# A change to a kernel

A Trainium2 kernel in raw Bass. Each change is traced through the code before it is run; then its result is given, and at the end why.

## The kernel

This version passes the check below. Parts that the changes do not touch are left out, as marked.

~~~python
from contextlib import ExitStack
import numpy as np
import concourse.bass as bass
from concourse import mybir
F32 = mybir.dt.float32
F16 = mybir.dt.float16
ALU = mybir.AluOpType
ACT = mybir.ActivationFunctionType
AX = mybir.AxisListType
P = 128
C, H, W = 32, 256, 256
HW = H * W
GROUP = 2
NG = C // GROUP
M0, M1 = 16, 32
R = P // C
NKH = M1 // R
EPS = 1e-5
N_GROUP = GROUP * HW
CH = 8
NCH = C // CH
BLOCKS = H // R + 1
STEPS = H // R // 2
PER = 8
W2 = W + 2
W3 = W + 4
SHIFT = 2
# ... lines 28 to 59 left out
def four_convolutions(nc, B, x, w0r, w0i, coeff_r, coeff_i, proj_t, w3_t, bias3, w5_t,
                      dft_real, dft_imag, rows, cols, same_group, own_group, pick, column0, centre, y):
    spectrum = nc.dram_tensor("spectrum_dram", (B, 2, M1, C, 2, M1), F32, kind="Internal").ap()
    keep = ExitStack()
    with keep:
        def sb(name, shape, dt=F32, at=keep):
            return at.enter_context(nc.sbuf_tensor(name, shape, dt))
        def sem(name, at=keep):
            return at.enter_context(nc.semaphore(name))
        bank = [keep.enter_context(nc.psum_tensor(f"bank{n}", [P, 512], F32)) for n in range(8)]
# ... lines 70 to 90 left out
def analysis(nc, B, x, dft_real, dft_imag, spec, records, bank):
    own = ExitStack()
    with own:
        def sb(name, shape, dt=F32):
            return own.enter_context(nc.sbuf_tensor(name, shape, dt))
        def sem(name):
            return own.enter_context(nc.semaphore(name))
# ... lines 98 to 101 left out
        tables_loaded = sem("tables_loaded")
# ... lines 103 to 110 left out
        def _(sp):
            sp.dma_start(t_real[:], dft_real).then_inc(tables_loaded, 16)
            sp.dma_start(t_imag[:], dft_imag).then_inc(tables_loaded, 16)
            with sp.Fori(0, B) as b:
                for k in range(NCH):
                    sp.wait_ge(rows_done, b * NCH + (k + 1))
                    sp.wait_ge(stats_done, b * NCH + (k + 1))
                    for h in range(2):
                        src = x[b, CH * k:CH * (k + 1), P * h:P * (h + 1), :].rearrange("c y x -> y c x")
                        sp.dma_start(tile[k][:, h], src).then_inc(chunk_loaded[k], 16)
        @block.tensor
        def _(pe):
            pe.sem_inc(rows_done, NCH)
            pe.sem_inc(cols_done, 1)
            pe.wait_ge(tables_loaded, 32)
            with pe.Fori(0, B) as b:
                for k in range(NCH):
                    pe.wait_ge(chunk_loaded[k], b * 32 + 32)
                    pe.wait_ge(rows_copied, b * NCH + (k + 1))
                    for c in range(CH):
                        for xh in range(2):
                            out = bank[2 * (k % 2) + xh][:, 2 * M1 * c:2 * M1 * (c + 1)]
                            for yh in range(2):
                                last = nc.tensor.matmul(out, tile[k][:, yh, c, P * xh:P * (xh + 1)], t_real[:, yh, :],
                                                        start=(yh == 0), stop=(yh == 1))
                    last.then_inc(rows_done, 1)
                pe.wait_ge(rows_copied, b * NCH + (2 + NCH))
                pe.wait_ge(cols_copied, b + 1)
                for g in range(NKH):
                    out = bank[4][:, 2 * M1 * g:2 * M1 * (g + 1)]
                    for n, (xh, part) in enumerate([(0, 0), (0, 1), (1, 0), (1, 1)]):
                        last = nc.tensor.matmul(out, half_dft[:, xh, part, R * g:R * (g + 1), :],
                                                (t_real, t_imag)[part][:, xh, :], start=(n == 0), stop=(n == 3))
                last.then_inc(cols_done, 1)
        @block.scalar
        def _(act):
            act.sem_inc(rows_copied, 2)
            act.sem_inc(cols_copied, 1)
            with act.Fori(0, B) as b:
                act.wait_ge(cols_done, b + 1)
                for k in range(NCH):
                    act.wait_ge(rows_done, b * NCH + (NCH + k + 1))
                    for xh in range(2):
                        last = nc.scalar.activation(
                            half_dft[:, xh, :, :, CH * k:CH * (k + 1)].rearrange("p r f c -> p c (r f)"),
                            bank[2 * (k % 2) + xh][:, :].rearrange("p (c f) -> p c f", c=CH), ACT.Copy)
                    last.then_inc(rows_copied, 1)
                act.wait_ge(cols_done, b + 2)
                nc.scalar.activation(spec[:, b, :, :, :].rearrange("p g r f -> p (g r f)"), bank[4][:, :],
                                     ACT.Copy).then_inc(cols_copied, 1)
        @block.vector
        def _(dve):
            dve.sem_inc(stats_done, NCH)
            with dve.Fori(0, B) as b:
                for k in range(NCH):
                    dve.wait_ge(chunk_loaded[k], b * 32 + 32)
                    for g in range(CH // GROUP):
                        for h in range(2):
                            n = 2 * (h * NG + k * CH // GROUP + g)
                            last = nc.vector.bn_stats(
                                records[:, b, n:n + 2, :].rearrange("p n t -> p (n t)"),
                                tile[k][:, h, GROUP * g:GROUP * (g + 1), :].rearrange("p c x -> p (c x)"))
                    last.then_inc(stats_done, 1)
def mixing(nc, B, w0r, w0i, coeff_r, coeff_i, proj_t, w3_t, bias3, w5_t, same_group, own_group, pick, column0,
# ... lines 175 to 177 left out
    with own:
        def sb(name, shape, dt=F32):
            return own.enter_context(nc.sbuf_tensor(name, shape, dt))
        def sem(name):
            return own.enter_context(nc.semaphore(name))
        HF = M1 // 2
        HALVES = 2 * NKH
# ... lines 185 to 192 left out
        low = scaled[0]
# ... lines 194 to 210 left out
        DC = slice(0, C)
        tables_loaded = sem("mix_tables_loaded")
# ... lines 213 to 242 left out
        def taps(n):
            for blk in range(2):
                for rin in range(R):
                    for rout in range(R):
                        d = R * blk + rin - rout
                        if 0 <= d < n:
                            yield rin, blk, rout, d if n == TAPS3 else n - 1 - d
        N_TAPS = sum(1 for t in (TAPS3, TAPS5) for _ in taps(t))
        N_TABLES = 9 + R
        block = own.enter_context(nc.Block())
        @block.sync
        def _(sp):
            for dst, src in ((group_sum[:], same_group), (pick_sb[:], pick), (own_group_sb[:], own_group),
                             (column0_sb[:], column0.rearrange("p g r -> p (g r)")), (centre_sb[:], centre)):
                sp.dma_start(dst, src).then_inc(tables_loaded, 16)
            for part in range(2):
                sp.dma_start(proj[C * part:C * (part + 1), :], proj_t).then_inc(tables_loaded, 16)
                sp.dma_start(w0[C * part:C * (part + 1)], (w0r, w0i)[part]).then_inc(tables_loaded, 16)
            for r in range(R):
                sp.dma_start(bias_sb[C * r:C * (r + 1), :], bias3).then_inc(tables_loaded, 16)
            sp.wait_ge(toeplitz_cleared, 2)
            for dst, src, n in ((t3, w3_t, TAPS3), (t5, w5_t, TAPS5)):
                for rin, blk, rout, tap in taps(n):
                    sp.dma_start(dst[C * rin:C * (rin + 1), blk, :, C * rout:C * (rout + 1)],
                                 src[:, tap, :, :]).then_inc(toeplitz_loaded, 16)
            for g in range(NKH):
                if g >= 1:
                    sp.wait_ge(coeff_turned, g)
                for part in range(2):
                    sp.dma_start(coeff_in[C * part:C * (part + 1)],
                                 (coeff_r, coeff_i)[part][:, :, R * g:R * (g + 1), :]).then_inc(coeff_loaded, 16)
            sp.wait_ge(delta_ready, 1)
            for part, src in enumerate((delta, spec)):
                if part:
                    sp.wait_ge(turned_real, 1)
                    sp.wait_ge(turned_imag, 1)
                for b in range(B):
                    sp.dma_start(spectrum[b, part].rearrange("(g q) c r f -> (q c) g (r f)", q=R),
                                 src[:, b].rearrange("p g r f -> p g (r f)")).then_inc(written, 16)
            sp.wait_ge(written, 16 * 2 * B)
        @block.tensor
        def _(pe):
            pe.wait_ge(tables_loaded, 16 * N_TABLES)
            pe.wait_ge(cleared, 1)
            pe.wait_ge(squares_ready, 1)
# ... lines 288 to 309 left out
            nc.tensor.matmul(bank[0][:, 0:2 * B], group_sum[:], ends[:].rearrange("p k b -> p (k b)"),
                             start=True, stop=True).then_inc(ends_summed, 1)
            def combine(n):
                g, half = n // 2, n % 2
# ... lines 314 to 342 left out
            nc.tensor.matmul(bank[0][:, 0:2 * B], group_sum[:], ends[:].rearrange("p k b -> p (k b)"),
                             start=True, stop=True).then_inc(ends_summed, 1)
        @block.gpsimd
        def _(pool):
            nc.gpsimd.memset(t3[:], 0.0).then_inc(toeplitz_cleared, 1)
            nc.gpsimd.memset(t5[:], 0.0).then_inc(toeplitz_cleared, 1)
            nc.gpsimd.memset(ones[:], 1.0 / (4 * P)).then_inc(cleared, 1)
            def turn(g):
                pool.wait_ge(coeff_loaded, 32 * (g + 1))
                if g >= 1:
                    pool.wait_ge(combined, 2 * g)
                nc.gpsimd.tensor_copy(coeff[:].rearrange("p f q c -> p c q f"), coeff_in[:]).then_inc(coeff_turned, 1)
            turn(0)
            pool.wait_ge(layer0_done, 1)
            for n in range(2):
                nc.gpsimd.memset(diagonal[n], 0.0).then_inc(cleared, 1)
            pool.wait_ge(toeplitz_loaded, 16 * N_TAPS)
            pool.wait_ge(tables_loaded, 16 * N_TABLES)
            for t, w, c, n in ((t3, w3, w3_centre, CENTRE3), (t5, w5, w5_centre, CENTRE5)):
                nc.gpsimd.tensor_copy(w[:, 0], t[:]).then_inc(toeplitz_split, 1)
                nc.gpsimd.tensor_copy(c[:], t[:, :, n, :]).then_inc(toeplitz_split, 1)
            pool.wait_ge(toeplitz_split, 4)
            for t, w in ((t3, w3), (t5, w5)):
                nc.gpsimd.tensor_tensor(w[:, 1], t[:], w[:, 0], ALU.subtract).then_inc(toeplitz_split, 1)
            for n in range(HALVES):
                if n % 2 == 0 and n // 2 + 1 < NKH:
                    turn(n // 2 + 1)
                pool.wait_ge(mixed_ready, n + 1)
                for dst in (spec, delta):
                    part = dst[:, :, n // 2, :, HF * (n % 2):HF * (n % 2 + 1)]
                    nc.gpsimd.tensor_tensor(part, part, mixed[n % 2][:], ALU.add).then_inc(mixed_added, 1)
        @block.scalar
        def _(act):
            def energies(k):
                act.wait_ge(centred, k + 1)
                for b in range(B):
                    if B * k + b:
                        act.wait_ge(energy_ready, B * k + b)
                    nc.scalar.activation(junk[:], spec[:, b].rearrange("p g r f -> p (g r f)"), ACT.Square,
                                         accum_out=energy[:, k, b:b + 1]).then_inc(energy_ready, 1)
            def root(k, out):
                act.wait_ge(variance_ready, k + 1)
                nc.scalar.activation(out[:], var[:], ACT.Sqrt, bias=eps[:]).then_inc(root_ready, 1)
            root(0, std)
            energies(0)
            act.wait_ge(low_summed, 1)
            nc.scalar.activation(low_s[:].rearrange("p f r b -> p (f r b)"), bank[1][0:2 * C, 0:M0 * 2 * B],
                                 ACT.Copy).then_inc(low_copied, 1)
            energies(1)
            root(1, std)
            act.wait_ge(cleared, 3)
            for n in range(HALVES):
                act.wait_ge(combined, n + 1)
                if n >= 2:
                    act.wait_ge(product_done, n - 1)
                for q in range(R):
                    rows_q = slice(C * q, C * (q + 1))
                    last = nc.scalar.activation(diagonal[n % 2][rows_q, 0, :, rows_q],
                                                bank[4 + 2 * (n % 2)][rows_q, :].rearrange("p (f o) -> p f o", o=C),
                                                ACT.Copy)
                last.then_inc(diagonal_real, 1)
            energies(2)
            root(2, std2)
            act.wait_ge(delta_ready, 1)
            nc.scalar.activation(spec[:, :, :, 1, :].rearrange("p b g f -> p (b g) f"),
                                 delta[:, :, :, 0, :].rearrange("p b g f -> p (b g) f"), ACT.Copy,
                                 scale=-1.0).then_inc(turned_imag, 1)
        @block.vector
        def _(dve):
            chain = [0]
            def link(ins):
                chain[0] += 1
                ins.then_inc(dve_step, 1)
                dve.wait_ge(dve_step, chain[0])
            def put(out, a, b, op):
                link(nc.vector.tensor_tensor(out, a, b, op))
            def scale(out, a, k, op=ALU.mult):
                link(nc.vector.tensor_scalar(out, a, k, None, op))
            def axpy(out, a, k, b):
                link(nc.vector.scalar_tensor_tensor(out, a, k, b, ALU.mult, ALU.add))
            def over_images(t, n):
                return t[:, :, None].to_broadcast([P, B, n])
# ... lines 425 to 430 left out
            axpy(moment2[:], rec_var, 1.0 / W, moment2[:])
            dve.sem_inc(squares_ready, 1)
            dve.wait_ge(moments_summed, 1)
            dve.wait_ge(tables_loaded, 16 * N_TABLES)
            put(masked[:], bank[0][:, 0:2 * B * NG].rearrange("p (k g) -> p k g", g=NG),
                own_group_sb[:, None, :].to_broadcast([P, 2 * B, NG]), ALU.mult)
# ... lines 437 to 439 left out
            put(var[:], q0, tmp[:], ALU.subtract)
            dve.sem_inc(variance_ready, 1)
            axpy(spec_dc, m0[DC], -float(HW), spec_dc)
            dve.sem_inc(centred, 1)
            link(nc.vector.tensor_copy(dc0[DC], spec_dc))
            link(nc.vector.tensor_copy(total[:], m0))
            dve.wait_ge(root_ready, 1)
            link(nc.vector.reciprocal(rstd[:], std[:]))
            g_low = [spec[:, :, g, :, 0:M0] for g in range(M0 // R)]
            low0, low1 = low[:, 0, :, :, 0:M0], low[:, 1, :, :, 0:M0]
            put(low0, g_low[0], g_low[1], ALU.add)
            for g in g_low[2:]:
# ... lines 452 to 455 left out
            link(nc.vector.tensor_copy(low1[:, :, 1, :], low0[:, :, 0, :]))
            dve.sem_inc(low_ready, 1)
            dve.wait_ge(layer0_done, 1)
            dve.wait_ge(energy_ready, B)
# ... lines 460 to 465 left out
            for g in range(M0 // R):
                put(g_low[g], g_low[g], delta[:, :, g, :, 0:M0], ALU.add)
            dve.sem_inc(centred, 1)
            link(nc.vector.tensor_copy(dc1[DC], spec_dc))
            def change(k, dc_old2, dc_old, dc_new):
# ... lines 471 to 476 left out
                link(nc.vector.tensor_copy(ends[DC, 1], dc_new))
                dve.sem_inc(ends_ready, 1)
                dve.wait_ge(ends_summed, k)
                scale(mean[:], bank[0][:, B:2 * B], 1.0 / N_GROUP)
                axpy(var[:], bank[0][:, 0:B], 1.0 / HW / N_GROUP, var[:])
                put(tmp[:], mean[:], mean[:], ALU.mult)
                put(var[:], var[:], tmp[:], ALU.subtract)
                dve.sem_inc(variance_ready, 1)
                put(total[:], total[:], mean[:], ALU.add)
            change(1, dc0[DC], dc0[DC], dc1[DC])
# ... lines 487 to 490 left out
            def normalise(g):
                if g >= 2:
                    dve.wait_ge(product_done, 2 * (g - 1))
                s = scaled[g % 2]
                put(s[:, 0].rearrange("p b r f -> p b (r f)"), spec[:, :, g].rearrange("p b r f -> p b (r f)"),
                    over_images(rstd, 2 * M1), ALU.mult)
                scale(s[:, 1, :, 0, :], s[:, 0, :, 1, :], -1.0)
                link(nc.vector.tensor_copy(s[:, 1, :, 1, :], s[:, 0, :, 0, :]))
                dve.sem_inc(scaled_ready, 1)
            def lay_out(n):
                dve.wait_ge(combined, n + 1)
                if n >= 2:
                    dve.wait_ge(product_done, n - 1)
                for q in range(R):
                    rows_q = slice(C * q, C * (q + 1))
                    last = nc.vector.tensor_copy(diagonal[n % 2][rows_q, 1, :, rows_q],
                                                 bank[5 + 2 * (n % 2)][rows_q, :].rearrange("p (f o) -> p f o", o=C))
                last.then_inc(diagonal_imag, 1)
# ... lines 509 to 511 left out
            for n in range(HALVES):
                if n % 2 == 0 and n // 2 + 1 < NKH:
                    normalise(n // 2 + 1)
                if n + 1 < HALVES:
# ... lines 516 to 521 left out
                if n % 2 == 0:
                    column = mixed[n % 2][:, :, :, 0]
                    put(column, column, column0_sb[:, None, n:n + 2].to_broadcast([P, B, 2]), ALU.mult)
                dve.sem_inc(mixed_ready, 1)
            dve.wait_ge(mixed_added, 2 * HALVES)
            dve.sem_inc(centred, 1)
            change(2, dc1[DC], dc1c[DC], spec_dc)
            dve.wait_ge(root_ready, 3)
# ... lines 530 to 532 left out
            scale(delta[DC, :, 0, 0, 0], delta[DC, :, 0, 0, 0], 0.5)
            dve.sem_inc(delta_ready, 1)
            nc.vector.tensor_copy(spec[:, :, :, 0, :].rearrange("p b g f -> p (b g) f"),
                                  delta[:, :, :, 1, :].rearrange("p b g f -> p (b g) f")).then_inc(turned_real, 1)
            dve.wait_ge(toeplitz_loaded, 16 * N_TAPS)
            link(nc.vector.tensor_reduce(w5_sum[:], t5[:].rearrange("p k t m -> p m (k t)"), AX.X, ALU.add))
def spatial(nc, B, x, rows, cols, spectrum, y, bank, std2, rstd2, bias2, group_sum, centre_sb, w3, w5, w3_centre,
            w5_centre, w5_sum, eps):
    own = ExitStack()
    with own:
        def sb(name, shape, dt=F32):
            return own.enter_context(nc.sbuf_tensor(name, shape, dt))
        def sem(name):
            return own.enter_context(nc.semaphore(name))
        RING = 2 * PER
        CHUNK = RING // 2
        CHUNKS = (BLOCKS - 1) // CHUNK
        PAIRS = STEPS // 2
        x0 = sb("x0", [P, RING, W])
        x2 = sb("x2", [P, 2, W])
        n2 = sb("n2", [P, BLOCKS, 2, W2], F16)
        x3 = sb("x3", [P, BLOCKS + SHIFT, W3])
        n3 = x3[:].bitcast(F16).rearrange("p j (h w) -> p j h w", h=2)
        x4 = [sb(f"x4_{n}", [P, 4, W]) for n in range(2)]
        wave = sb("wave", [P, H + R, C], F16)
        image_spec = sb("image_spec", [2 * M1, C, 2 * M1])
        rows_sb = sb("rows_sb", [2 * M1, H])
        cols_sb = sb("cols_sb", [P, 2, W], F16)
        records3 = sb("records3", [P, BLOCKS, 6])
        moments3 = sb("moments3", [P, 3])
        centre3, centre5 = sb("centre3", [P, 2, P]), sb("centre5", [P, 2, P])
        stats3 = sb("stats3", [P, 2])
        var3, std3, rstd3, shift3, const4 = (sb(n, [P, 1]) for n in ("var3", "std3", "rstd3", "shift3", "const4"))
        std2_b, rstd2_b, bias2_b = (sb(n, [P, 1]) for n in ("std2_b", "rstd2_b", "bias2_b"))
        tables_loaded = sem("tables_loaded")
        edges_cleared = sem("edges_cleared")
        spec_loaded = sem("spec_loaded")
# ... lines 570 to 573 left out
        synth_done = sem("synth_done")
        x2_ready = sem("x2_ready")
        n2_high = sem("n2_high")
        n2_low = sem("n2_low")
        image_ready = sem("image_ready")
        conv3_done = sem("conv3_done")
        x3_ready = sem("x3_ready")
        x3_recorded = sem("x3_recorded")
        columns_done = sem("columns_done")
        rows_done = sem("rows_done")
        stat_step = sem("stat_step")
        moments_ready = sem("moments_ready")
        moments_summed = sem("moments_summed")
        var3_ready = sem("var3_ready")
        std3_ready = sem("std3_ready")
        rstd3_ready = sem("rstd3_ready")
        const_summed = sem("const_summed")
        const4_ready = sem("const4_ready")
        w5_ready = sem("w5_ready")
        n3_high = sem("n3_high")
        n3_low = sem("n3_low")
        conv5_done = sem("conv5_done")
        x4_ready = sem("x4_ready")
        x4_stored = [sem(f"x4_stored{n}") for n in range(2)]
        S1 = STEPS + 1
        x_rows = x.rearrange("b c (j r) w -> b r c j w", r=R)
        y_rows = y.rearrange("b c (j r) w -> b r c j w", r=R)
        def n_blocks(tail):
            return 1 if tail else 2
        block = own.enter_context(nc.Block())
        @block.sync
        def _(sp):
            sp.dma_start(rows_sb[:], rows).then_inc(tables_loaded, 16)
            sp.dma_start(cols_sb[:], cols).then_inc(tables_loaded, 16)
            for n in range(2):
                sp.dma_start(x4[n][:, 0, 0:2 * M1], cols.bitcast(F32)[:, 0, 0:2 * M1]).then_inc(x4_stored[n], 16)
            sp.wait_ge(edges_cleared, 4)
            with sp.Fori(0, B) as b:
                sp.wait_ge(wave_summed, b * 8 + 1)
                sp.dma_start(image_spec[:].rearrange("p c f -> p (c f)"),
                             spectrum[b].rearrange("s k c r f -> (s k) (c r f)")).then_inc(spec_loaded, 16)
                for k in range(CHUNKS + 1):
                    sp.wait_ge(x2_ready, b * S1 + (1 + (max(0, CHUNK // 2 * (k - 1)) if k >= 2 else 0)))
                    at = CHUNK * k % RING
                    for r in range(R):
                        back = 1 if r < 2 else 0
                        j0, j1 = max(CHUNK * k, back), min(CHUNK * (k + 1), H // R + back)
                        if j0 >= j1:
                            continue
                        sp.dma_start(x0[C * r:C * (r + 1), at + j0 - CHUNK * k:at + j1 - CHUNK * k, :],
                                     x_rows[b, (r + 2) % R, :, j0 - back:j1 - back, :]).then_inc(x0_loaded[k % 2], 16)
        half_total = [sum(16 * (R if k < CHUNKS else 2) for k in range(h, CHUNKS + 1, 2)) for h in range(2)]
        @block.tensor
        def _(pe):
            def row_dft(b):
                pe.wait_ge(spec_loaded, b * 16 + 16)
                for t in range(C // 4):
                    if t == 0:
                        pe.wait_ge(x2_ready, b * S1 + 1)
                    if t >= 2:
                        pe.wait_ge(wave_high, b * 8 + (t - 1))
                        pe.wait_ge(wave_low, b * 8 + (t - 1))
                    for n in range(2):
                        c = 4 * t + 2 * n
                        last = nc.tensor.matmul(bank[4 + t % 2][:, H * n:H * (n + 1)],
                                                image_spec[:, c:c + 2, :].rearrange("p c f -> p (c f)"), rows_sb[:],
                                                start=True, stop=True)
                    last.then_inc(wave_summed, 1)
            def synth(b, s, parity, tail=False):
                for n in range(n_blocks(tail)):
                    out = bank[4 + parity][:, W * n:W * (n + 1)]
                    lhs = wave[:, bass.ds(s * (2 * R) + R * n, R), :].rearrange("p r c -> p (r c)")
                    for part in range(2):
                        last = nc.tensor.matmul(out, lhs, cols_sb[:, part, :], start=(part == 0), stop=(part == 1))
                last.then_inc(synth_done, 1)
            def synth_wait(b, s, first):
                if first:
                    pe.wait_ge(wave_high, b * 8 + 8)
                    pe.wait_ge(wave_low, b * 8 + 8)
                else:
                    pe.wait_ge(x2_ready, b * S1 + s)
            def conv(taps, src, w, out, s, nb, blocks, columns, lead):
                todo = [(wh, xh, blk, t) for wh, xh in ((0, 0), (1, 0), (0, 1)) for blk in range(blocks)
                        for t in range(taps)]
                for n, (wh, xh, blk, t) in enumerate(todo):
                    at = columns(t)
                    last = nc.tensor.matmul(out[:, 0:W * nb], w[:, wh, blk, t, :],
                                            src[:, bass.ds(s * 2 + blk, nb), xh, at:at + W],
                                            start=(n == 0), stop=(n == len(todo) - 1))
                return last
            def conv3(b):
                pe.wait_ge(image_ready, b * 3 + 3)
                pe.wait_ge(n2_low, b * S1 + S1)
                pe.wait_ge(tables_loaded, 32)
                with pe.Fori(0, STEPS // 2) as i:
                    for u in range(2):
                        pe.wait_ge(x3_ready, b * S1 + i * 2 + (2 if u == 0 else 2))
                        conv(TAPS3, n2, w3, bank[u], i * 2 + u, 2, 2, lambda t: t, 0).then_inc(conv3_done, 1)
                pe.wait_ge(x3_ready, b * S1 + (STEPS + 1))
                conv(TAPS3, n2, w3, bank[0], STEPS, 1, 1, lambda t: t, 0).then_inc(conv3_done, 1)
            def moments(b):
                pe.wait_ge(moments_ready, b + 1)
                nc.tensor.matmul(bank[6][:, 0:2], group_sum[:], moments3[:, 0:2], start=True,
                                 stop=True).then_inc(moments_summed, 1)
            def constant(b):
                pe.wait_ge(rstd3_ready, b + 1)
                nc.tensor.matmul(bank[7][:, 0:1], w5_sum[:], shift3[:], start=True, stop=True).then_inc(const_summed, 1)
            def conv5_step(b, s, u):
                pe.wait_ge(n3_low, b * S1 + (s + 3))
                pe.wait_ge(x4_ready, b * STEPS + (s + 1))
                conv(TAPS5, n3, w5, bank[2 + u % 2], s, 2, 2, lambda t: TAPS5 - 1 - t, 0).then_inc(conv5_done, 1)
            def conv5(b, with_next):
                pe.wait_ge(w5_ready, b + 1)
                if with_next:
                    synth_wait(b + 1, 0, True)
                    synth(b + 1, 0, 0)
                last_body = STEPS // PER - 1
                def body(i, tail):
                    for u in range(PER):
                        s = i * PER + u
                        if with_next:
                            t = tail and u == PER - 1
                            synth_wait(b + 1, s + 1, False)
                            synth(b + 1, s + 1, (u + 1) % 2, tail=t)
                        conv5_step(b, s, u)
                with pe.Fori(0, last_body) as i:
                    body(i, False)
                body(last_body, True)
            pe.wait_ge(tables_loaded, 32)
            pe.sem_inc(wave_summed, 1)
            pe.wait_ge(edges_cleared, 4)
            row_dft(0)
            synth_wait(0, 0, True)
            synth(0, 0, 0)
            with pe.Fori(0, STEPS // 2 - 1) as i:
                for u in range(2):
                    synth_wait(0, i * 2 + (u + 1), False)
                    synth(0, i * 2 + (u + 1), (u + 1) % 2)
            synth_wait(0, STEPS - 1, False)
            synth(0, STEPS - 1, 1)
            synth_wait(0, STEPS, False)
            synth(0, STEPS, 0, tail=True)
            with pe.Fori(0, B - 1) as b:
                conv3(b)
                row_dft(b + 1)
                moments(b)
                constant(b)
                conv5(b, True)
            conv3(B - 1)
            moments(B - 1)
            constant(B - 1)
            conv5(B - 1, False)
        @block.gpsimd
        def _(pool):
            def reflect(b, j0, count, done):
                pool.wait_ge(x3_ready, b * S1 + done)
                pool.wait_ge(tables_loaded, 32)
                for to, at in ((0, 2), (W + 1, W - 1), (W + 2, W - 2), (W + 3, 3)):
                    last = nc.gpsimd.tensor_copy(x3[:, bass.ds(j0, count), to:to + 1],
                                                 x3[:, bass.ds(j0, count), at:at + 1])
                last.then_inc(columns_done, 1)
            nc.gpsimd.memset(n2[:, :, :, 0:1], 0.0).then_inc(edges_cleared, 1)
            nc.gpsimd.memset(n2[:, :, :, W + 1:W + 2], 0.0).then_inc(edges_cleared, 1)
            nc.gpsimd.memset(wave[:], 0.0).then_inc(edges_cleared, 1)
            nc.gpsimd.memset(x0[:], 0.0).then_inc(edges_cleared, 1)
            with pool.Fori(0, B) as b:
                with pool.Fori(0, CHUNKS) as k:
                    reflect(b, k * CHUNK + SHIFT, CHUNK, k * (CHUNK // 2) + (CHUNK // 2 + 2))
                reflect(b, BLOCKS - 1 + SHIFT, 1, S1 + 2)
        @block.scalar
        def _(act):
            def wave_parts(b):
                for t in range(C // 4):
                    act.wait_ge(wave_summed, b * 8 + (t + 2))
                    for e in range(2):
                        half = slice(2 * M1 * e, 2 * M1 * (e + 1))
                        last = nc.scalar.activation(
                            wave[0:2 * M1, 2:H + 2, 4 * t + e:4 * t + e + 3:2].rearrange("p y c -> p c y"),
                            bank[4 + t % 2][half, :].rearrange("p (c y) -> p c y", c=2), ACT.Copy)
                    last.then_inc(wave_high, 1)
            def normalise2(b, s, tail=False):
                nb = n_blocks(tail)
                act.wait_ge(x2_ready, b * S1 + s + 2)
                nc.scalar.activation(n2[:, bass.ds(s * 2, nb), 0, 1:W + 1], x2[:, 0:nb, :], ACT.Copy,
                                     scale=rstd2_b[:]).then_inc(n2_high, 1)
            def take_x3(b):
                act.wait_ge(image_ready, b * 3 + 2)
                with act.Fori(0, STEPS // 2) as i:
                    for u in range(2):
                        act.wait_ge(conv3_done, b * S1 + i * 2 + (u + 1))
                        nc.scalar.activation(x3[:, bass.ds(i * 4 + (2 * u + SHIFT), 2), 1:W + 1],
                                             bank[u][:].rearrange("p (j w) -> p j w", j=2), ACT.Identity,
                                             bias=bias2_b[:]).then_inc(x3_ready, 1)
                act.wait_ge(conv3_done, b * S1 + S1)
                nc.scalar.activation(x3[:, BLOCKS - 1 + SHIFT, 1:W + 1], bank[0][:, 0:W], ACT.Identity,
                                     bias=bias2_b[:]).then_inc(x3_ready, 1)
                act.wait_ge(columns_done, b * (CHUNKS + 1) + (CHUNKS + 1))
                act.wait_ge(x3_recorded, b * S1 + S1)
                for to_row, to_block, of_row, of_block in ((0, 0, 2, 0), (1, BLOCKS - 1, 3, BLOCKS - 2),
                                                           (2, BLOCKS - 1, 2, BLOCKS - 2), (3, BLOCKS - 1, 3, 0)):
                    last = nc.scalar.activation(x3[C * to_row:C * (to_row + 1), to_block + SHIFT, :],
                                                x3[C * of_row:C * (of_row + 1), of_block + SHIFT, :], ACT.Copy)
                last.then_inc(rows_done, 1)
            def normalise3(b, s, tail=False):
                nb = n_blocks(tail)
                act.wait_ge(n3_low, b * S1 + s + 1)
                nc.scalar.activation(n3[:, bass.ds(s * 2, nb), 0, :], x3[:, bass.ds(s * 2 + SHIFT, nb), :], ACT.Copy,
                                     scale=rstd3[:]).then_inc(n3_high, 1)
            def take_x4(b, s, u):
                act.wait_ge(conv5_done, b * STEPS + s + 1)
                if u % 2 == 0:
                    act.wait_ge(x4_stored[u // 2 % 2], b * (PAIRS // 2 * 64) + (s // 4 * 64 + 16) if isinstance(s, int)
                                else b * (PAIRS // 2 * 64) + (s - u) * 16 + (u // 4 * 64 + 16))
                nc.scalar.activation(x4[u // 2 % 2][:, 2 * (u % 2):2 * (u % 2) + 2, :],
                                     bank[2 + u % 2][:].rearrange("p (j w) -> p j w", j=2), ACT.Identity,
                                     bias=const4[:]).then_inc(x4_ready, 1)
            def store_x4(b, s, u):
                act.wait_ge(x4_ready, b * STEPS + s + 4)
                for r in range(R):
                    act.dma_start(y_rows[b, r, :, bass.ds(s * 2, 4), :],
                                  x4[u // 2 % 2][C * r:C * (r + 1), :, :]).then_inc(x4_stored[u // 2 % 2], 16)
            def conv5(b, with_next):
                act.wait_ge(rstd3_ready, b + 1)
                act.wait_ge(rows_done, b + 1)
                normalise3(b, 0)
                normalise3(b, 1)
                if with_next:
                    normalise2(b + 1, 0)
                with act.Fori(2, PER) as s:
                    normalise3(b, s)
                act.wait_ge(const4_ready, b + 1)
                def body(i, tail):
                    for u in range(PER):
                        s = i * PER + u
                        if not tail:
                            normalise3(b, s + PER)
                        elif u == 0:
                            normalise3(b, STEPS, tail=True)
                        if with_next:
                            normalise2(b + 1, s + 1, tail=tail and u == PER - 1)
                        take_x4(b, s, u)
                        if u % 2 == 1:
                            store_x4(b, s - 1, u - 1)
                last_body = STEPS // PER - 1
                with act.Fori(0, last_body) as i:
                    body(i, False)
                body(last_body, True)
            act.sem_inc(x3_ready, 2)
            act.sem_inc(x4_ready, 2)
            act.sem_inc(n3_high, 1)
            act.wait_ge(edges_cleared, 4)
            wave_parts(0)
            with act.Fori(0, STEPS) as s:
                normalise2(0, s)
            normalise2(0, STEPS, tail=True)
            with act.Fori(0, B - 1) as b:
                take_x3(b)
                wave_parts(b + 1)
                act.wait_ge(var3_ready, b + 1)
                nc.scalar.activation(std3[:], var3[:], ACT.Sqrt, bias=eps[:]).then_inc(std3_ready, 1)
                conv5(b, True)
            take_x3(B - 1)
            act.wait_ge(var3_ready, B)
            nc.scalar.activation(std3[:], var3[:], ACT.Sqrt, bias=eps[:]).then_inc(std3_ready, 1)
            conv5(B - 1, False)
            for n in range(2):
                act.wait_ge(x4_stored[n], 16 + B * (PAIRS // 2) * 64)
        @block.vector
        def _(dve):
            STAT_LINKS = 5
            IMAGE_LINKS = 5
            def image_rstd(b):
                nc.vector.tensor_copy(rstd2_b[:], rstd2[:, bass.ds(b, 1)]).then_inc(image_ready, 1)
                dve.wait_ge(image_ready, b * 3 + 1)
            def image_weights(b):
                nc.vector.tensor_copy(bias2_b[:], bias2[:, bass.ds(b, 1)]).then_inc(image_ready, 1)
                nc.vector.tensor_copy(std2_b[:], std2[:, bass.ds(b, 1)]).then_inc(weight_step, 1)
                dve.wait_ge(weight_step, b * 3 + 1)
                nc.vector.scalar_tensor_tensor(centre3[:], centre_sb[:], std2_b[:], w3_centre[:], ALU.mult,
                                               ALU.add).then_inc(weight_step, 1)
                dve.wait_ge(weight_step, b * 3 + 2)
                nc.vector.tensor_copy(w3[:, 0, :, CENTRE3, :], centre3[:]).then_inc(weight_step, 1)
                dve.wait_ge(weight_step, b * 3 + 3)
                nc.vector.tensor_tensor(w3[:, 1, :, CENTRE3, :], centre3[:], w3[:, 0, :, CENTRE3, :],
                                        ALU.subtract).then_inc(image_ready, 1)
            def wave_parts(b):
                for t in range(C // 4):
                    dve.wait_ge(wave_high, b * 8 + (t + 1))
                    for e in range(2):
                        half = slice(2 * M1 * e, 2 * M1 * (e + 1))
                        c = slice(4 * t + e, 4 * t + e + 3, 2)
                        last = nc.vector.tensor_tensor(wave[2 * M1:4 * M1, 2:H + 2, c].rearrange("p y c -> p c y"),
                                                       bank[4 + t % 2][half, :].rearrange("p (c y) -> p c y", c=2),
                                                       wave[0:2 * M1, 2:H + 2, c].rearrange("p y c -> p c y"),
                                                       ALU.subtract)
                    last.then_inc(wave_low, 1)
            def normalise2(b, s, at, tail=False, wait=None):
                nb = n_blocks(tail)
                if wait is not None:
                    dve.wait_ge(x0_loaded[wait[0]], b * half_total[wait[0]] + wait[1])
                dve.wait_ge(synth_done, b * S1 + s + 1)
                nc.vector.tensor_tensor(x2[:, 0:nb, :], bank[4 + at // 2 % 2][:, 0:W * nb].rearrange("p (j w) -> p j w", j=nb),
                                        x0[:, at:at + nb, :], ALU.add).then_inc(x2_ready, 1)
                dve.wait_ge(n2_high, b * S1 + s + 1)
                low = nc.vector.scalar_tensor_tensor(n2[:, bass.ds(s * 2, nb), 1, 1:W + 1], x2[:, 0:nb, :], rstd2_b[:],
                                                     n2[:, bass.ds(s * 2, nb), 0, 1:W + 1], ALU.mult, ALU.subtract)
                if not tail:
                    low.then_inc(n2_low, 1)
                    dve.wait_ge(n2_low, b * S1 + s + 1)
                else:
                    low.then_inc(edge_step, 1)
                    dve.wait_ge(edge_step, b + 1)
                    nc.vector.memset(n2[0:2 * C, 0, :, 1:W + 1], 0.0)
                    nc.vector.memset(n2[2 * C:4 * C, BLOCKS - 1, :, 1:W + 1], 0.0).then_inc(n2_low, 1)
            def x0_wait(step):
                if step % (CHUNK // 2):
                    return None
                k = step // (CHUNK // 2)
                total = sum(16 * (R if j < CHUNKS else 2) for j in range(k % 2, k + 1, 2))
                return k % 2, total
            def records(b):
                with dve.Fori(0, STEPS) as s:
                    dve.wait_ge(x3_ready, b * S1 + s + 3)
                    for n in range(2):
                        last = nc.vector.bn_stats(records3[:, bass.ds(s * 2 + n, 1), :].rearrange("p n t -> p (n t)"),
                                                  x3[:, bass.ds(s * 2 + (n + SHIFT), 1), 1:W + 1].rearrange("p n w -> p (n w)"))
                    last.then_inc(x3_recorded, 1)
                dve.wait_ge(x3_ready, b * S1 + (S1 + 2))
                nc.vector.bn_stats(records3[:, BLOCKS - 1, :], x3[:, BLOCKS - 1 + SHIFT, 1:W + 1]).then_inc(x3_recorded, 1)
                dve.wait_ge(x3_recorded, b * S1 + S1)
                dve.wait_ge(tables_loaded, 32)
                nc.vector.bn_aggr(moments3[:, 0:2], records3[:, 0:BLOCKS - 1, :].rearrange("p n t -> p (n t)")).then_inc(stat_step, 1)
                dve.wait_ge(stat_step, b * STAT_LINKS + 1)
                dve.wait_ge(tables_loaded, 32)
                nc.vector.bn_aggr(moments3[0:C, 0:2], records3[0:C, 1:BLOCKS, :].rearrange("p n t -> p (n t)")).then_inc(stat_step, 1)
                dve.wait_ge(stat_step, b * STAT_LINKS + 2)
                nc.vector.scalar_tensor_tensor(moments3[:, 1:2], moments3[:, 0:1], moments3[:, 0:1], moments3[:, 1:2],
                                               ALU.mult, ALU.add).then_inc(moments_ready, 1)
            def statistics(b):
                dve.wait_ge(moments_summed, b + 1)
                nc.vector.tensor_scalar(stats3[:], bank[6][:, 0:2], 1.0 / (GROUP * R), None, ALU.mult).then_inc(stat_step, 1)
                dve.wait_ge(stat_step, b * STAT_LINKS + 3)
                nc.vector.tensor_tensor(moments3[:, 2:3], stats3[:, 0:1], stats3[:, 0:1], ALU.mult).then_inc(stat_step, 1)
                dve.wait_ge(stat_step, b * STAT_LINKS + 4)
                nc.vector.tensor_tensor(var3[:], stats3[:, 1:2], moments3[:, 2:3], ALU.subtract).then_inc(var3_ready, 1)
                dve.wait_ge(std3_ready, b + 1)
                nc.vector.reciprocal(rstd3[:], std3[:]).then_inc(stat_step, 1)
                dve.wait_ge(stat_step, b * STAT_LINKS + 5)
                nc.vector.tensor_tensor(shift3[:], stats3[:, 0:1], rstd3[:], ALU.mult).then_inc(rstd3_ready, 1)
            def weights5(b):
                nc.vector.scalar_tensor_tensor(centre5[:], centre_sb[:], std3[:], w5_centre[:], ALU.mult,
                                               ALU.add).then_inc(weight5_step, 1)
                dve.wait_ge(weight5_step, b * 2 + 1)
                nc.vector.tensor_copy(w5[:, 0, :, CENTRE5, :], centre5[:]).then_inc(weight5_step, 1)
                dve.wait_ge(weight5_step, b * 2 + 2)
                nc.vector.tensor_tensor(w5[:, 1, :, CENTRE5, :], centre5[:], w5[:, 0, :, CENTRE5, :],
                                        ALU.subtract).then_inc(w5_ready, 1)
                dve.wait_ge(const_summed, b + 1)
                nc.vector.tensor_scalar(const4[:], bank[7][:, 0:1], -1.0, None, ALU.mult).then_inc(const4_ready, 1)
            def normalise3(b, s, tail=False):
                nb = n_blocks(tail)
                dve.wait_ge(n3_high, b * S1 + s + 2)
                nc.vector.scalar_tensor_tensor(n3[:, bass.ds(s * 2, nb), 1, :], x3[:, bass.ds(s * 2 + SHIFT, nb), :], rstd3[:],
                                               n3[:, bass.ds(s * 2, nb), 0, :], ALU.mult, ALU.subtract).then_inc(n3_low, 1)
            def conv5(b, with_next):
                dve.wait_ge(rows_done, b + 1)
                normalise3(b, 0)
                normalise3(b, 1)
                if with_next:
                    image_rstd(b + 1)
                    normalise2(b + 1, 0, 0, wait=x0_wait(0))
                with dve.Fori(2, PER) as s:
                    normalise3(b, s)
                def body(i, tail):
                    for u in range(PER):
                        s = i * PER + u
                        if not tail:
                            normalise3(b, s + PER)
                        elif u == 0:
                            normalise3(b, STEPS, tail=True)
                        if with_next:
                            wait = None
                            if (u + 1) % (CHUNK // 2) == 0:
                                k = (u + 1) // (CHUNK // 2)
                                half, count = k % 2, 16 * R * (1 + k // 2)
                                if tail and u == PER - 1:
                                    wait = (half, half_total[0])
                                else:
                                    wait = (half, i * (16 * R) + count)
                            normalise2(b + 1, s + 1, 2 * (u + 1) % RING, tail=tail and u == PER - 1, wait=wait)
                last_body = STEPS // PER - 1
                with dve.Fori(0, last_body) as i:
                    body(i, False)
                body(last_body, True)
            weight_step = sem("weight_step")
            weight5_step = sem("weight5_step")
            edge_step = sem("edge_step")
            dve.sem_inc(n3_low, 1)
            dve.sem_inc(x2_ready, 1)
            dve.wait_ge(edges_cleared, 4)
            image_rstd(0)
            wave_parts(0)
            with dve.Fori(0, STEPS // PER) as i:
                for u in range(PER):
                    wait = None
                    if u % (CHUNK // 2) == 0:
                        wait = (u // (CHUNK // 2), i * (16 * R) + 16 * R)
                    normalise2(0, i * PER + u, 2 * u, wait=wait)
            normalise2(0, STEPS, 0, tail=True, wait=(0, half_total[0]))
            image_weights(0)
            with dve.Fori(0, B - 1) as b:
                records(b)
                wave_parts(b + 1)
                statistics(b)
                weights5(b)
                conv5(b, True)
                image_weights(b + 1)
            records(B - 1)
            statistics(B - 1)
            weights5(B - 1)
            conv5(B - 1, False)
_TABLES = ["dft_real", "dft_imag", "rows", "cols", "same_group", "own_group", "pick", "column0", "centre"]
def kernel(x, L0_conv_weights_real, L0_conv_weights_imag, L1_conv_coeff_real, L1_conv_coeff_imag, L1_conv_proj,
           L2_conv_W, L2_conv_b, L3_conv_weight):
    import concourse.bacc as bacc
    from concourse.bass_utils import run_bass_kernel_spmd
    x = np.ascontiguousarray(x)
# ... lines 1001 to 1011 left out
    arrays.update({name: tables[name] for name in _TABLES})
    nc = bacc.Bacc("TRN2", target_bir_lowering=False, num_devices=1)
    ins, args = {}, []
    for name, a in arrays.items():
        a = np.ascontiguousarray(a)
        ins[f"{name}_in"] = a
        args.append(nc.dram_tensor(f"{name}_in", a.shape, mybir.dt.from_np(a.dtype), kind="ExternalInput").ap())
    y = nc.dram_tensor("y_out", x.shape, F32, kind="ExternalOutput").ap()
# ... lines 1020 to 1023 left out
~~~

## The check

Each version is built for the chip and then run in the instruction-level simulator with its race detector on. The run must end, and the outputs must be finite and agree with the reference within bounds. A version can fail by a data race, a semaphore race, a deadlock, NaN or inf, wrong values, a read of memory that it has not written, or a refusal by the build. The simulator fills memory that was never written with NaN and refuses most reads of bytes that still belong to an earlier tile. The race detector takes semaphore waits and drains, with what follows from them, as order. Queue order serves between TensorE's matmuls and transposes, except in the row-tile case below; on another engine it does not order a compute instruction's write after an earlier compute instruction's read, whatever the distance. It also counts as data races, when nothing orders them, two engines on one PSUM bank and 32-partition quadrant, reads included; two matmuls from different row tiles of one tiling mode into one bank and quadrant; and two Pool instructions in which different Q7 cores both read or both write the same 16 partitions, the cores being counted from each operand's start partition. A wait on an engine's compute instruction covers its earlier compute instructions. Most reads of SBUF or PSUM bytes last written under another tensor's name are refused, padding included.

## Change 1, to the kernel above

~~~diff
--- before.py
+++ after.py
@@ -549,7 +549,7 @@
         CHUNKS = (BLOCKS - 1) // CHUNK
         PAIRS = STEPS // 2
         x0 = sb("x0", [P, RING, W])
-        x2 = sb("x2", [P, 2, W])
+        x2 = [sb(f"x2_{n}", [P, 2, W]) for n in range(2)]
         n2 = sb("n2", [P, BLOCKS, 2, W2], F16)
         x3 = sb("x3", [P, BLOCKS + SHIFT, W3])
         n3 = x3[:].bitcast(F16).rearrange("p j (h w) -> p j h w", h=2)
@@ -594,6 +594,7 @@
         n3_low = sem("n3_low")
         conv5_done = sem("conv5_done")
         x4_ready = sem("x4_ready")
+        pe_waited, dve_waited, pool_waited = sem("pe_waited"), sem("dve_waited"), sem("pool_waited")
         x4_stored = [sem(f"x4_stored{n}") for n in range(2)]
         S1 = STEPS + 1
         x_rows = x.rearrange("b c (j r) w -> b r c j w", r=R)
@@ -663,8 +664,8 @@
                 return last
             def conv3(b):
                 pe.wait_ge(image_ready, b * 3 + 3)
-                pe.wait_ge(n2_low, b * S1 + S1)
-                pe.wait_ge(tables_loaded, 32)
+                pe.wait_ge(n2_low, b * S1 + (S1 + 2))
+                pe.sem_inc(pe_waited, 1)
                 with pe.Fori(0, STEPS // 2) as i:
                     for u in range(2):
                         pe.wait_ge(x3_ready, b * S1 + i * 2 + (2 if u == 0 else 2))
@@ -727,7 +728,7 @@
         def _(pool):
             def reflect(b, j0, count, done):
                 pool.wait_ge(x3_ready, b * S1 + done)
-                pool.wait_ge(tables_loaded, 32)
+                pool.sem_inc(pool_waited, 1)
                 for to, at in ((0, 2), (W + 1, W - 1), (W + 2, W - 2), (W + 3, 3)):
                     last = nc.gpsimd.tensor_copy(x3[:, bass.ds(j0, count), to:to + 1],
                                                  x3[:, bass.ds(j0, count), at:at + 1])
@@ -751,10 +752,10 @@
                             wave[0:2 * M1, 2:H + 2, 4 * t + e:4 * t + e + 3:2].rearrange("p y c -> p c y"),
                             bank[4 + t % 2][half, :].rearrange("p (c y) -> p c y", c=2), ACT.Copy)
                     last.then_inc(wave_high, 1)
-            def normalise2(b, s, tail=False):
+            def normalise2(b, s, parity, tail=False):
                 nb = n_blocks(tail)
                 act.wait_ge(x2_ready, b * S1 + s + 2)
-                nc.scalar.activation(n2[:, bass.ds(s * 2, nb), 0, 1:W + 1], x2[:, 0:nb, :], ACT.Copy,
+                nc.scalar.activation(n2[:, bass.ds(s * 2, nb), 0, 1:W + 1], x2[parity][:, 0:nb, :], ACT.Copy,
                                      scale=rstd2_b[:]).then_inc(n2_high, 1)
             def take_x3(b):
                 act.wait_ge(image_ready, b * 3 + 2)
@@ -798,7 +799,7 @@
                 normalise3(b, 0)
                 normalise3(b, 1)
                 if with_next:
-                    normalise2(b + 1, 0)
+                    normalise2(b + 1, 0, 0)
                 with act.Fori(2, PER) as s:
                     normalise3(b, s)
                 act.wait_ge(const4_ready, b + 1)
@@ -810,7 +811,7 @@
                         elif u == 0:
                             normalise3(b, STEPS, tail=True)
                         if with_next:
-                            normalise2(b + 1, s + 1, tail=tail and u == PER - 1)
+                            normalise2(b + 1, s + 1, (u + 1) % 2, tail=tail and u == PER - 1)
                         take_x4(b, s, u)
                         if u % 2 == 1:
                             store_x4(b, s - 1, u - 1)
@@ -823,9 +824,10 @@
             act.sem_inc(n3_high, 1)
             act.wait_ge(edges_cleared, 4)
             wave_parts(0)
-            with act.Fori(0, STEPS) as s:
-                normalise2(0, s)
-            normalise2(0, STEPS, tail=True)
+            with act.Fori(0, STEPS // 2) as i:
+                for u in range(2):
+                    normalise2(0, i * 2 + u, u)
+            normalise2(0, STEPS, 0, tail=True)
             with act.Fori(0, B - 1) as b:
                 take_x3(b)
                 wave_parts(b + 1)
@@ -872,14 +874,15 @@
                 if wait is not None:
                     dve.wait_ge(x0_loaded[wait[0]], b * half_total[wait[0]] + wait[1])
                 dve.wait_ge(synth_done, b * S1 + s + 1)
-                nc.vector.tensor_tensor(x2[:, 0:nb, :], bank[4 + at // 2 % 2][:, 0:W * nb].rearrange("p (j w) -> p j w", j=nb),
+                dve.wait_ge(n2_low, b * S1 + s + 1)
+                x2_s = x2[at // 2 % 2][:, 0:nb, :]
+                nc.vector.tensor_tensor(x2_s, bank[4 + at // 2 % 2][:, 0:W * nb].rearrange("p (j w) -> p j w", j=nb),
                                         x0[:, at:at + nb, :], ALU.add).then_inc(x2_ready, 1)
                 dve.wait_ge(n2_high, b * S1 + s + 1)
-                low = nc.vector.scalar_tensor_tensor(n2[:, bass.ds(s * 2, nb), 1, 1:W + 1], x2[:, 0:nb, :], rstd2_b[:],
+                low = nc.vector.scalar_tensor_tensor(n2[:, bass.ds(s * 2, nb), 1, 1:W + 1], x2_s, rstd2_b[:],
                                                      n2[:, bass.ds(s * 2, nb), 0, 1:W + 1], ALU.mult, ALU.subtract)
                 if not tail:
                     low.then_inc(n2_low, 1)
-                    dve.wait_ge(n2_low, b * S1 + s + 1)
                 else:
                     low.then_inc(edge_step, 1)
                     dve.wait_ge(edge_step, b + 1)
@@ -901,10 +904,10 @@
                 dve.wait_ge(x3_ready, b * S1 + (S1 + 2))
                 nc.vector.bn_stats(records3[:, BLOCKS - 1, :], x3[:, BLOCKS - 1 + SHIFT, 1:W + 1]).then_inc(x3_recorded, 1)
                 dve.wait_ge(x3_recorded, b * S1 + S1)
-                dve.wait_ge(tables_loaded, 32)
+                dve.sem_inc(dve_waited, 1)
                 nc.vector.bn_aggr(moments3[:, 0:2], records3[:, 0:BLOCKS - 1, :].rearrange("p n t -> p (n t)")).then_inc(stat_step, 1)
                 dve.wait_ge(stat_step, b * STAT_LINKS + 1)
-                dve.wait_ge(tables_loaded, 32)
+                dve.sem_inc(dve_waited, 1)
                 nc.vector.bn_aggr(moments3[0:C, 0:2], records3[0:C, 1:BLOCKS, :].rearrange("p n t -> p (n t)")).then_inc(stat_step, 1)
                 dve.wait_ge(stat_step, b * STAT_LINKS + 2)
                 nc.vector.scalar_tensor_tensor(moments3[:, 1:2], moments3[:, 0:1], moments3[:, 0:1], moments3[:, 1:2],
@@ -970,6 +973,7 @@
             edge_step = sem("edge_step")
             dve.sem_inc(n3_low, 1)
             dve.sem_inc(x2_ready, 1)
+            dve.sem_inc(n2_low, 2)
             dve.wait_ge(edges_cleared, 4)
             image_rstd(0)
             wave_parts(0)
~~~

### Trace

1. The hunks, in order.
 - `x2` becomes two SBUF tensors `x2_0` and `x2_1`, each [P,2,W] F32.
 - Three semaphores are added: `pe_waited`, `dve_waited`, `pool_waited`.
 - `conv3` on PE waits `n2_low` at `b * S1 + (S1 + 2)`; its `tables_loaded` wait becomes `pe.sem_inc(pe_waited, 1)`.
 - `reflect` on Pool swaps its `tables_loaded` wait for `pool.sem_inc`.
 - ACT `normalise2` takes `parity` and reads `x2[parity]`.
 - The ACT callers in `conv5` pass 0 and `(u + 1) % 2`; the first-image loop becomes pairs, with the tail at 0.
 - DVE `normalise2` waits `n2_low` before writing `x2[at // 2 % 2]`; the wait after `low` goes.
 - `records` on DVE swaps two `tables_loaded` waits for increments.
 - `dve.sem_inc(n2_low, 2)` is added at the start.

2. Constants: H=256 and R=4 give BLOCKS=65, STEPS=32, S1=33, RING=16, CHUNK=8, PER=8.

3. Space. Each `x2` half is 2·256·4 = 2048 bytes, so growth is 2048 bytes per partition.
 - Spatial tensors: x0 16384, x2 4096, n2 65·2·258·2 = 67080, x3 67·260·4 = 69680, x4 8192, wave 258·32·2 = 16512, image_spec 8192, rows_sb 1024, cols_sb 1024, records3 1560, centre3 and centre5 2048. The sum is 195792, plus well under 500 for the small tiles even when padded.
 - Passed-in tensors, with shapes inferred from use: w3 2·2·3·128·2 = 3072, w5 5120, the two centres 2048, w5_sum 512, group_sum 512, centre_sb 1024. The sum is 12288.
 - The total is 208080 plus small tiles, against about 208 KiB (the Trainium skill on SBUF size: 224 KiB less 16 KiB scratch). About 4.5 KB remains.
 - Whether anything else is alive is decided in the left-out part of `four_convolutions`. The printed tensors fit; a residual risk stays.

4. Do the parities of writer and reader agree? In the first image DVE passes `2 * u`, so `at // 2 % 2` is u%2 with s = 8i+u. ACT uses u of s = 2i+u. Step 0 is 0/0, step 17 is 1/1, step 31 is 1/1. The tail has at=0 and ACT 0. In `conv5`, DVE passes `2 * (u + 1) % RING`: u=0 gives 2, parity 1; u=6 gives 14, parity 1; u=7 gives 0, parity 0. ACT `(u + 1) % 2` gives 1, 1, 0. Every printed call carries the new argument, and no bare `x2[:` slice remains. The names match step for step.

5. Is the read of x2 by `low` still ordered after its write on the same queue? The Trainium skill says a same-engine read-after-write on VectorE is not safe by queue order. Here `x2_ready` rises with the write, ACT waits `b * S1 + s + 2` (initial 1, so step s is written), then raises `n2_high`, and DVE waits `n2_high` at b·33+s+1 before `low`. The path through ACT supplies the order, and covers both halves alike.

6. Can the write of step s meet the DVE read of step s-2 in the same half? `n2_low` starts at 2, and after lows 0..s-2 of image b it is 2+33b+(s-1) = 33b+s+1, exactly the new wait. For b=0: s=0 wants 1 and s=1 wants 2, both met by the initial 2; s=2 wants 3, low 0 done; s=17 wants 18, low 15 done; tail s=32 wants 33, low 30 done. ACT's read of step s-2 ended before DVE passed that step's `n2_high`. The half is free.

7. The image boundary has two consecutive uses of half 0: tail s=32, then s=0 of the next image. The wait at s=0 is 33(b+1)+1 = 33b+34, which only proves lows through step 31, leaving the tail's `low` unproven by this semaphore. The tail branch, however, keeps `low.then_inc(edge_step, 1)` and `dve.wait_ge(edge_step, b + 1)`. DVE has therefore seen the tail read complete before its memsets, and so before the next image. At s=1 the wait is 33b+35, which includes the tail memset. The gap is filled by `edge_step`.

8. What else did the removed `dve.wait_ge(n2_low, ...)` guard?
 - `rstd2_b`, rewritten by `image_rstd(b + 1)`: the last `low` of the old image is covered by `edge_step`, and that wait covers the earlier lows. ACT's reads are covered by `n2_high`.
 - The n2 edge memsets overwrite block 0, written by low 0, and block 64, written by the tail; `edge_step` again precedes them.
 - Different steps write disjoint n2 blocks, 2s and 2s+1.
 - `normalise3` writes n3 over x3 bytes that its step s-1 read. Its `n3_high` wait needs ACT's high s, which waited `n3_low` at b·33+s+1, that is low s-1 done. That chain never used `n2_low`.
 - x0 slots are released to SP by `x2_ready`, raised by the add that reads x0. No dependency is left open.

9. Does `conv3` wait for the right total? After the tail memset of image b the count is 2+33b+33 = 33b+35, equal to `b * S1 + (S1 + 2)`. The tail `low` raises `edge_step`, not `n2_low`, so one increment per step holds. Waiting one less would have missed the memset; this count does not.

10. Could the new DVE waits block for ever, or meet unordered increments? The lows needed at step s precede it in the same program, and DVE has already passed their `n2_high` waits when it reaches step s. `synth` for s still waits `x2_ready` at b·33+s, unaffected. All increments of `n2_low` come from DVE in program order: the initial 2, then lows and the memset; VectorE is strict FIFO in the Trainium skill's account. No other engine increments it, so no cycle and no ambiguous wait appears.

11. Were the dropped `tables_loaded` waits needed? Only `rows_sb` and `cols_sb` arrive under that semaphore. Both are read by PE alone, in `row_dft` and `synth`, and PE executes `pe.wait_ge(tables_loaded, 32)` before `row_dft(0)`. Pool copies x3 columns behind `x3_ready`. The `bn_aggr` calls read records3 behind `x3_recorded` at b·33+33, and the second follows the `stat_step` wait. Those waits carried no data dependency.

12. Do the new increments add a hazard? `pe_waited`, `dve_waited` and `pool_waited` are each raised by one engine and waited on by none, so no wait can be satisfied wrongly. They count B, 2B and 9B, and they touch no operand. New tensor operands start at partition 0 with legal F32 shapes, and the add still takes one PSUM input.

13. The forecast is a pass. The riskiest access is the write of `x2_0` at s=0 of the next image after the tail's read, ordered by `dve.wait_ge(edge_step, b + 1)`; elsewhere `dve.wait_ge(n2_low, b * S1 + s + 1)` orders it. The remaining doubt is SBUF space held by unprinted lines.

Verdict before the run: it passes the check (chance of passing: 90 in 100).

### Result

The version passed the check.

## Why change 1 passed

A near version failed with a data race:

~~~text
RaceCondition: Single-core race (core 0)
WRITE(x2) without proper synchronization with prior op READ(x2) which is DVE instruction #710, but this WRITE is only synchronized with DVE instructions through #709.
[cut]
~~~

From that version to this one (the hunks that bear on the fault; 3 others are left out):

~~~diff
--- before.py
+++ after.py
@@ -550,5 +550,5 @@
         PAIRS = STEPS // 2
         x0 = sb("x0", [P, RING, W])
-        x2 = sb("x2", [P, 2, W])
+        x2 = [sb(f"x2_{n}", [P, 2, W]) for n in range(2)]
         n2 = sb("n2", [P, BLOCKS, 2, W2], F16)
         x3 = sb("x3", [P, BLOCKS + SHIFT, W3])
@@ -665,5 +665,5 @@
             def conv3(b):
                 pe.wait_ge(image_ready, b * 3 + 3)
-                pe.wait_ge(n2_low, b * S1 + S1)
+                pe.wait_ge(n2_low, b * S1 + (S1 + 2))
                 pe.sem_inc(pe_waited, 1)
                 with pe.Fori(0, STEPS // 2) as i:
@@ -753,8 +753,8 @@
                             bank[4 + t % 2][half, :].rearrange("p (c y) -> p c y", c=2), ACT.Copy)
                     last.then_inc(wave_high, 1)
-            def normalise2(b, s, tail=False):
+            def normalise2(b, s, parity, tail=False):
                 nb = n_blocks(tail)
                 act.wait_ge(x2_ready, b * S1 + s + 2)
-                nc.scalar.activation(n2[:, bass.ds(s * 2, nb), 0, 1:W + 1], x2[:, 0:nb, :], ACT.Copy,
+                nc.scalar.activation(n2[:, bass.ds(s * 2, nb), 0, 1:W + 1], x2[parity][:, 0:nb, :], ACT.Copy,
                                      scale=rstd2_b[:]).then_inc(n2_high, 1)
             def take_x3(b):
@@ -874,8 +875,10 @@
                     dve.wait_ge(x0_loaded[wait[0]], b * half_total[wait[0]] + wait[1])
                 dve.wait_ge(synth_done, b * S1 + s + 1)
-                nc.vector.tensor_tensor(x2[:, 0:nb, :], bank[4 + at // 2 % 2][:, 0:W * nb].rearrange("p (j w) -> p j w", j=nb),
+                dve.wait_ge(n2_low, b * S1 + s + 1)
+                x2_s = x2[at // 2 % 2][:, 0:nb, :]
+                nc.vector.tensor_tensor(x2_s, bank[4 + at // 2 % 2][:, 0:W * nb].rearrange("p (j w) -> p j w", j=nb),
                                         x0[:, at:at + nb, :], ALU.add).then_inc(x2_ready, 1)
                 dve.wait_ge(n2_high, b * S1 + s + 1)
-                low = nc.vector.scalar_tensor_tensor(n2[:, bass.ds(s * 2, nb), 1, 1:W + 1], x2[:, 0:nb, :], rstd2_b[:],
+                low = nc.vector.scalar_tensor_tensor(n2[:, bass.ds(s * 2, nb), 1, 1:W + 1], x2_s, rstd2_b[:],
                                                      n2[:, bass.ds(s * 2, nb), 0, 1:W + 1], ALU.mult, ALU.subtract)
                 if not tail:
@@ -971,4 +974,5 @@
             dve.sem_inc(n3_low, 1)
             dve.sem_inc(x2_ready, 1)
+            dve.sem_inc(n2_low, 2)
             dve.wait_ge(edges_cleared, 4)
             image_rstd(0)
~~~

Rule, from the check and the message: outside TensorE, queue order does not order a compute instruction's write after an earlier compute instruction's read. The weak place is DVE `normalise2`. `low` reads x2 and, with the old `dve.wait_ge(n2_low, b * S1 + s + 1)` after it gone, the next add must not reuse those bytes unproven.

The near version has one `x2` and neither that trailing wait nor a new one. Its message says the WRITE(x2) is synchronized only through #709 while READ(x2) is #710. The pair is likely `low` of one step and the add of the next. Before change 1, the trailing wait protected it.

The passing version alternates two halves by `at // 2 % 2` and waits `n2_low` before the add. With `dve.sem_inc(n2_low, 2)`, step s of image b waits for 33b+s+1 = 2+33b+(s-1), so lows 0 to s-2 are complete, which frees that half. ACT reads the same half through `parity`. `conv3` waits 33b+35, again including the initial 2.

At the image boundary the tail and the next step 0 both use half 0. There `n2_low` proves only steps through 31; `dve.wait_ge(edge_step, b + 1)` proves the tail's read. Whether a chip would lose data without these waits was not run.

The trace in hindsight. The forecast was right. Step 6 decided it, and step 7 closed the image boundary that step 6's formula leaves open.

Step 3 is false in one term: "wave 258·32·2 = 16512". The code has `[P, H + R, C]`, so 260·32·2 = 16640. The first sum becomes 195920 and the total 208208 before small tiles, still about 4,600 bytes under about 212,800.

Step 3 also rested on inferred shapes and on left-out lines of `four_convolutions`; the successful build settles that space doubt. No other number fails on recount. The run met no race or deadlock on the new waits.

To carry over. When a trailing wait on a VectorE read is replaced by a double buffer with a wait before the write, recount the lagged semaphore for each reuse, and check separately the step pair at an image boundary where the same half is used twice running.
